# A change to a kernel

A Trainium2 kernel in raw Bass. Each change is traced through the code before it is run; then its result is given, and at the end why.

## The inputs

From the reference program:

~~~python
kernel_name = 'mk_gnn_ffn_d2_gnn_r16_b7a4e7'
~~~

The reference program's inputs, by name, type and shape:

~~~text
x: float32 [6250, 256]
src: int32 [100000]
dst: int32 [100000]
edge_attr_64: float32 [100000, 64]
L0_gnn_W_fc: float32 [256, 256]
L0_gnn_W_e: float32 [64, 256]
L0_gnn_attn_h: float32 [8, 32]
L0_gnn_attn_e: float32 [8, 32]
L0_gnn_attn_t: float32 [8, 32]
L0_gnn_bias: float32 [8, 32]
L0_ffn_sW1: float32 [256, 256]
L0_ffn_sb1: float32 [256]
L0_ffn_sW2: float32 [256, 128]
L0_ffn_sb2: float32 [128]
L0_ffn_sW3: float32 [128, 256]
L0_ffn_sb3: float32 [256]
L0_ffn_eW1: float32 [4, 256, 128]
L0_ffn_eb1: float32 [4, 128]
L0_ffn_eW2: float32 [4, 128, 64]
L0_ffn_eb2: float32 [4, 64]
L0_ffn_eW3: float32 [4, 64, 256]
L0_ffn_eb3: float32 [4, 256]
L0_ffn_gW: float32 [256, 4]
L0_ffn_gb: float32 [4]
L1_gnn_W_src: float32 [256, 256]
L1_gnn_gamma: float32 [256]
L1_gnn_beta: float32 [256]
L1_ffn_router_w: float32 [32, 256]
L1_ffn_router_b: float32 [32]
L1_ffn_W1: float32 [32, 256, 64]
L1_ffn_b1: float32 [32, 64]
L1_ffn_W2: float32 [32, 64, 256]
L1_ffn_b2: float32 [32, 256]
~~~

## The kernel

This version passes the check below. Parts that the changes do not touch are left out, as marked.

~~~python
from contextlib import ExitStack, contextmanager
import concourse.bass as bass
from concourse import mybir
fp32 = mybir.dt.float32
bf16 = mybir.dt.bfloat16
i32 = mybir.dt.int32
u32 = mybir.dt.uint32
ALU = mybir.AluOpType
ACT = mybir.ActivationFunctionType
AX = mybir.AxisListType
P = 125
N, E, D = 6250, 100000, 256
NT = N // P
ES = E // P
KD = D // 128
H0, HD = 8, 32
# ... lines 17 to 22 left out
UT = 16
EPS = 1e-5
SLOPE = 0.2
LOW = -1.0e30
# ... lines 27 to 29 left out
ds = bass.ds
def hold(eng, sem, value, pace):
    eng.wait_ge(sem, value)
    eng.sem_inc(pace, 1)
# ... lines 34 to 47 left out
def program(nc, x, src, dst, edge_attr, W_fc, W_e, attn_h, attn_e, attn_t, bias, sW1, sb1, sW2, sb2, sW3, sb3,
# ... lines 49 to 60 left out
    with ctx:
        def sb(stack, name, shape, dt=fp32):
            return stack.enter_context(nc.sbuf_tensor(name, shape, dt))
# ... lines 64 to 69 left out
        def gather_sem(name):
            return ctx.enter_context(nc.semaphore(name))
# ... lines 72 to 78 left out
                    def _(sp):
                        for one in current[-1][1]:
                            sp.sem_clear(one)
                current.pop()
        def sems(name, n):
            return [sem(f"{name}{k}") for k in range(n)]
        sem.gather = lambda name, n=1: [gather_sem(f"{name}{k}") for k in range(n)]
        pace = {e: ctx.enter_context(nc.semaphore(f"pace_{e}")) for e in ("pe", "act", "dve", "pool", "sp")}
# ... lines 87 to 89 left out
        iota = sb(ctx, "iota", [128, 128])
# ... lines 91 to 98 left out
        RELT = sb(ctx, "RELT", [P, ES])
# ... lines 100 to 102 left out
        with phase(), ExitStack() as s:
            X = sb(s, "X0", [P, NT * D])
            constants(nc, sem, ident, iota, below, ones, epsc)
            embed_nodes(nc, sb, ps, sem, sems, pace, x, W_fc, attn_h, attn_t, X, MEAN, RSTD, ident, epsc, FT, ETD)
        with phase():
            prepare_edges(nc, sb, ps, sem, sems, pace, src, dst, edge_attr, W_e, attn_e, ident, iota, below,
                          ETD, STARTD, PRED, CONTD, RANKD, DEG, RDEG, FIRSTI, RANKI, SRCT, RELT, BASEI)
        with phase(), ExitStack() as s:
            ACC = sb(s, "ACC0", [128, KD * NR])
            attend(nc, sb, ps, sem, sems, pace, FT, PRED, CONTD, ident, iota, SRCT, RELT, BASEI, ACC)
            rank_rows(nc, sb, ps, sem, sems, pace, "a", ident, None, ACC, RSUMD)
        X = sb(ctx, "X", [P, NT * D])
        with phase():
            add_attention(nc, sb, sem, sems, pace, x, RSUMD, RANKI, bias, X)
# ... lines 117 to 119 left out
        with phase(), ExitStack() as s:
            norm_stats(nc, sb, sem, "c", X, MEAN, RSTD, epsc)
            store_normed(nc, sb, sem, sems, pace, X, MEAN, RSTD, XND)
            ACC = sb(s, "ACC1", [128, KD * NR])
            sum_segments(nc, sb, ps, sem, sems, pace, "b", XND, iota, SRCT, RELT, BASEI, ACC)
# ... lines 125 to 131 left out
def constants(nc, sem, ident, iota, below, ones, epsc):
# ... lines 133 to 147 left out
def norm_stats(nc, sb, sem, tag, X, MEAN, RSTD, epsc):
    stats_done, sd_done = sem(f"stats_done_{tag}"), sem(f"sd_done_{tag}")
    with ExitStack() as s:
# ... lines 151 to 153 left out
        with nc.Block() as block:
# ... lines 155 to 167 left out
            def _(act):
                act.wait_ge(stats_done, 1)
                nc.scalar.activation(SD[:, :], MV[:, :, 1], ACT.Sqrt, bias=epsc[0:P, :]).then_inc(sd_done, 1)
def embed_nodes(nc, sb, ps, sem, sems, pace, x, W_fc, attn_h, attn_t, X, MEAN, RSTD, ident, epsc, FT, ETD):
    x_in, w_in = sem("x_in"), sem("w_in")
    with ExitStack() as s:
# ... lines 174 to 179 left out
            def _(sp):
                sp.dma_start(W[:, :, 0:D], W_fc.rearrange("(k p) n -> p k n", p=128)).then_inc(w_in, 16)
                sp.dma_start(AH[:, :], attn_h.rearrange("h d -> (h d)").partition_broadcast(128)).then_inc(w_in, 16)
                sp.dma_start(AT[:, :], attn_t.rearrange("h d -> (h d)").partition_broadcast(128)).then_inc(w_in, 16)
                xv = x.rearrange("(p i) d -> p (i d)", i=NT)
                sp.dma_start(X[0:112, :], xv[0:112, :], max_dma_last_dim=4096).then_inc(x_in, 16)
                sp.dma_start(X[112:P, :], xv[112:P, :], max_dma_last_dim=4096).then_inc(x_in, 16)
                sp.wait_ge(w_in, 48)
                sp.wait_ge(x_in, 32)
            @block.vector
            def _(dve):
                dve.wait_ge(w_in, 48)
                for n, a in enumerate((AH, AT)):
                    for k in range(KD):
                        nc.vector.tensor_tensor(TMP[:, :], W[:, k, 0:D], a[:, :], ALU.mult)
                        dve.drain()
                        nc.vector.tensor_reduce(W[:, k, D + n * H0:D + (n + 1) * H0],
                                                TMP[:, :].rearrange("p (h d) -> p h d", d=HD), AX.X, ALU.add)
                        dve.drain()
# ... lines 199 to 211 left out
        with nc.Block() as block:
            @block.vector
            def _(dve):
                with dve.Fori(0, NT // GT) as g:
                    for k in range(GT):
                        hold(dve, xn_free[k], g + 1, pace["dve"])
                        i = g * GT + k
                        nc.vector.tensor_scalar(xn[k][:, :], X[:, ds(i * D, D)], MEAN[:, ds(i, 1)],
                                                RSTD[:, ds(i, 1)], ALU.subtract, ALU.mult).then_inc(xn_ready[k], 1)
# ... lines 221 to 240 left out
            def _(act):
                for k in range(GT):
                    act.sem_inc(row_free[k], 1)
                with act.Fori(0, NT // GT) as g:
                    for k in range(GT):
                        hold(act, t_ready[k], g + 1, pace["act"])
                        nc.scalar.activation(xnT[k][:, :], pT[k][:, 0:2 * P], ACT.Copy).then_inc(xT_ready[k], 1)
                    for k in range(GT):
                        hold(act, f_ready[k], g + 1, pace["act"])
                        hold(act, stored[k], g * 32 + 32, pace["act"])
                        nc.scalar.activation(row[k][:, :], pF[k][0:P, 0:WX], ACT.Copy).then_inc(row_ready[k], 1)
# ... lines 252 to 266 left out
def prepare_edges(nc, sb, ps, sem, sems, pace, src, dst, edge_attr, W_e, attn_e, ident, iota, below,
                  ETD, STARTD, PRED, CONTD, RANKD, DEG, RDEG, FIRSTI, RANKI, SRCT, RELT, BASEI):
    C = 16
    NCH = ES // C
    with ExitStack() as s:
        V = sb(s, "V", [P, ES * H0])
# ... lines 273 to 276 left out
        with ExitStack() as t:
            QI = sb(t, "QI", [QB, ES // QB, P], i32)
            QF = sb(t, "QF", [QB, ES // QB, P])
            ebuf = [sb(t, f"ebuf{k}", [P, C * DE]) for k in range(2)]
            eT = [sb(t, f"eT{k}", [128, C // 2 * P]) for k in range(2)]
            hotA = [sb(t, f"hotA{k}", [P, C, P], bf16) for k in range(2)]
            hotB = [sb(t, f"hotB{k}", [P, C, NT], bf16) for k in range(2)]
# ... lines 284 to 291 left out
            pS = [ps(t, f"pS{k}", [128, 512]) for k in range(2)]
# ... lines 293 to 338 left out
                def _(pe):
                    pe.wait_ge(prep, 2)
                    for b in range(ES // QB):
                        if b:
                            pe.wait_ge(qc, b)
                        nc.tensor.transpose(pQ[0:P, 0:QB], QF[:, b, :], ident[0:QB, 0:QB]).then_inc(qt, 1)
            e_in, e_free = sems("attr_in", 2), sems("attr_free", 2)
            tr, cp = sems("attr_T", 2), sems("attr_Tcopied", 2)
            sc, sc_free = sems("edge_scores", 2), sems("edge_scores_free", 2)
            hot, hot_free = sems("hot", 2), sems("hot_free", 2)
            ev = edge_attr.rearrange("(p j) d -> p (j d)", j=ES)
            with nc.Block() as block:
                @block.sync
                def _(sp):
                    with sp.Fori(0, NCH // 2) as g:
                        for k in range(2):
                            hold(sp, e_free[k], g + 1, pace["sp"])
                            j = (g * 2 + k) * (C * DE)
                            sp.dma_start(ebuf[k][:, :], ev[:, ds(j, C * DE)]).then_inc(e_in[k], 16)
                @block.tensor
                def _(pe):
# ... lines 360 to 365 stand in the diff
                        for k in range(2):
                            hold(pe, e_in[k], g * 16 + 16, pace["pe"])
                            for m in range(C // 2):
# ... lines 369 to 372 left out
                            hold(pe, hot[k], g + 1, pace["pe"])
                            for m in range(C):
                                last = nc.tensor.matmul(pH[0:P, 0:NT], hotA[k][:, m, :], hotB[k][:, m, :],
                                                        start=False, stop=False, skip_group_check=True)
                            last.then_inc(hot_free[k], 1)
                            hold(pe, cp[k], g + 1, pace["pe"])
                            pe.sem_inc(e_free[k], 1)
                            hold(pe, sc_free[k], g + 1, pace["pe"])
                            for m in range(C // 2):
                                last = nc.tensor.matmul(pS[k][0:P, m * 2 * H0:(m + 1) * 2 * H0],
                                                        eT[k][:, m * P:(m + 1) * P], VB[:, :], start=True, stop=True)
                            last.then_inc(sc[k], 1)
# ... lines 385 to 387 left out
                def _(act):
# ... lines 389 to 401 stand in the diff
                            hold(dve, hot_free[k], g + 1, pace["dve"])
                            for to, a, w in ((hotA, DA, P), (hotB, DB, NT)):
                                last = nc.vector.tensor_tensor(
# ... lines 405 to 412 stand in the diff
            UN = sb(t, "UN", [P, NT])
# ... lines 414 to 437 left out
                def _(pe):
                    pe.wait_ge(tot, 1)
                    for n in range(2):
                        last = nc.tensor.matmul(pQ[0:P, n:n + 1], below[0:P, 0:P], TOT[:, n:n + 1], start=True, stop=True)
                    last.then_inc(pre, 1)
# ... lines 443 to 467 left out
        with ExitStack() as t:
# ... lines 469 to 472 left out
            OFF = sb(t, "OFF", [P, 1])
# ... lines 474 to 484 left out
            with nc.Block() as block:
                @block.gpsimd
                def _(pool):
                    pool.indirect_dma_start(C0[:, :], None, ETD[:, :],
                                            bass.IndirectOffsetOnAxis(ap=DXI[:, 1:2], axis=0)).then_inc(c0_in, 16)
                @block.sync
                def _(sp):
# ... lines 492 to 501 left out
                    sp.dma_start(PRED.rearrange("(p j) h -> p (j h)", j=ES), V[:, :]).then_inc(out_, 16)
                    sp.wait_ge(out_, 32)
                @block.tensor
                def _(pe):
                    pe.wait_ge(rtot, 1)
                    nc.tensor.matmul(pR[0][0:P, 0:1], below[0:P, 0:P], TOTR[:, :], start=True, stop=True).then_inc(rpre, 1)
                    for b in range(ES // QB):
                        pe.wait_ge(rq_done, 1)
                        if b >= 2:
                            pe.wait_ge(rtc, b - 1)
                        nc.tensor.transpose(pR[b % 2][0:P, 0:QB], RQ[:, b, :], ident[0:QB, 0:QB]).then_inc(rt, 1)
                @block.vector
                def _(dve):
                    nc.vector.tensor_tensor(CONT[:, :], DX[:, 1:ES + 1], DX[:, 0:ES], ALU.is_equal).then_inc(c_done, 1)
# ... lines 516 to 525 left out
                    nc.vector.tensor_scalar(RK[:, :], RK[:, :], OFF[:, :], None, ALU.add).then_inc(rk_done, 1)
# ... lines 527 to 531 left out
                    nc.vector.tensor_tensor(V[:, :], V[:, :], F[:, :], ALU.add).then_inc(v_done, 1)
# ... lines 533 to 539 left out
                    for b in range(ES // QB):
                        dve.wait_ge(rt, b + 1)
                        nc.vector.tensor_copy(RELT[:, b * QB:(b + 1) * QB], pR[b % 2][0:P, 0:QB]).then_inc(rtc, 1)
def attend(nc, sb, ps, sem, sems, pace, FT, PRED, CONTD, ident, iota, SRCT, RELT, BASEI, ACC):
    NCH = ES // UT
    SL = 3
    HT = UT // 2
    RW = D + H0
    with ExitStack() as s:
        G = [sb(s, f"G{k}", [P, UT, RW]) for k in range(SL)]
        idx = [sb(s, f"aidx{k}", [P, UT], i32) for k in range(SL)]
        HOT = [sb(s, f"AHOT{k}", [P, UT, P]) for k in range(SL)]
# ... lines 552 to 554 left out
        SC = sb(s, "SCT", [P, H0, UT])
# ... lines 556 to 569 left out
        R = {n: sb(s, f"R_{n}", [H0, UT]) for n in ("pw", "pc", "mn", "d0", "d1", "ta", "sb", "sn", "al", "be", "aw", "an")}
# ... lines 571 to 581 left out
        NBK = 4
# ... lines 583 to 587 left out
            def _(sp):
                cv = CONTD.rearrange("(c m j) -> m c j", m=UT, j=P)
                for h in range(H0):
                    sp.dma_start(CONTU[h * UT:(h + 1) * UT, 0:NCH * P].rearrange("m (c j) -> m c j", j=P), cv).then_inc(ld, 16)
                sp.wait_ge(ld, 16 * H0)
# ... lines 593 to 632 left out
        g_free, idx_ready, pre_free = sem("arows_free"), sem("aidx_ready"), sem("pre_free")
        e_ready, u_ready, v_ready, x_ready = sem("scores_T"), sem("scores_U"), sem("scores_less_max"), sem("scores_exp")
        pen_ready, q_ready, qs_ready = sem("pen_ready"), sem("ends_ready"), sem("ends_by_head")
        xa_ready, xe_ready, s_ready, su_ready = sem("chain_args"), sem("chain_exp"), sem("shares_ready"), sem("shares_U")
        a_ready, at_ready, att_ready = sem("attn_U"), sem("attn_T"), sem("attn_ready")
        hot, hot_free, w_ready = sem("ahot"), sem("ahot_free"), sem("aweighted")
        fc_ready, val_ready = sems("firsts_ready", 2), sems("firsts_done", 2)
        prod, pfree = sems("aprod", NBK), sems("abank_free", NBK)
# ... lines 641 to 645 left out
        with nc.Block() as block:
            @block.gpsimd
            def _(pool):
                def gather(c, k, i, more=True):
                    hold(pool, g_free, c * WG + 1, pace["pool"])
                    nc.gpsimd.tensor_copy(idx[k][:, :], SRCT[:, ds(c * UT, UT)]).then_inc(idx_ready, 1)
# ... lines 652 to 660 left out
            def _(sp):
                pv = PRED.rearrange("(t p) h -> p t h", p=P)
                def load(c, k, i, more=True):
                    hold(sp, pre_free, c + 1, pace["sp"])
                    sp.dma_start(PRE[k][:, :, :], pv[:, ds(c * UT, UT), :]).then_inc(pre_in[k], 16)
                sp.sem_inc(pre_free, SL)
                rotate(sp, NCH, SL, lambda c, k, i: None, load)
            @block.scalar
            def _(act):
                regs = [[act.alloc_register(f"abase{h}_{m}") for m in range(HT)] for h in range(2)]
                acc = ACC[:, :].rearrange("p (c r) -> p c r", c=KD)
                def penalties(c):
                    nc.scalar.activation(CT[:, :], CONTU[:, ds(c * P, P + 1)], ACT.Copy)
                    nc.scalar.activation(PEN[:, :], CONTU[:, ds(c * P, P + 1)], ACT.Identity, bias=LOWC[:, :],
                                         scale=-LOW).then_inc(pen_ready, 1)
                def exponentials(c):
                    hold(act, v_ready, c + 1, pace["act"])
                    nc.scalar.activation(U["ex"][:, :], U["m"][:, :], ACT.Exp).then_inc(x_ready, 1)
                def chain(c):
                    hold(act, xa_ready, c + 1, pace["act"])
                    nc.scalar.activation(XA[:, :, :], XA[:, :, :], ACT.Exp).then_inc(xe_ready, 1)
                def attention(c):
                    hold(act, at_ready, c + 1, pace["act"])
                    nc.scalar.activation(ATT[:, :, :], pV[0:P, 0:128].rearrange("p (h m) -> p h m", m=UT),
                                         ACT.Copy).then_inc(att_ready, 1)
                def first(c, k, i):
                    act.sem_inc(fc_ready[1], 1)
                    for step in (penalties, exponentials, chain, attention):
                        step(c)
                def finish(h, n):
                    hold(act, val_ready[h], n, pace["act"])
                    for j in range(HT):
                        r = act.snap(regs[h][j], min_val=0, max_val=N - 1)
                        nc.scalar.activation(acc[:, :, ds(r, 1)], VAL[h][:, :, j:j + 1], ACT.Copy)
                def rest(c, k, i, more):
                    steps = {0: penalties, 3: exponentials, 9: chain}
                    for h in range(2):
                        act.load(regs[h], BASEI[0:1, ds(c * UT + h * HT, HT)])
                        for j in range(HT):
# ... lines 700 to 703 left out
                            hold(act, prod[b], c * CPB + m // NBK + 1, pace["act"])
# ... lines 705 to 707 left out
                            nc.scalar.activation(LC[h][:, :, j:j + 1], acc[:, :, ds(r, 1)], ACT.Copy)
                            nc.scalar.activation(FC[h][:, :, j:j + 1], sums[:, :, 0:1], ACT.Copy)
                            nc.scalar.activation(acc[:, :, ds(r + 1, P - 1)], sums[:, :, 1:P], ACT.Copy).then_inc(pfree[b], 1)
                        hold(act, pfree[NBK - 1], c * CPB + (h + 1) * (CPB // 2) + 1, pace["act"])
                        act.sem_inc(fc_ready[h], 1)
# ... lines 713 to 722 left out
            def _(pe):
                pe.sem_inc(g_free, SL * WG)
                pe.sem_inc(hot_free, SL)
                for b in range(NBK):
                    pe.sem_inc(pfree[b], 1)
# ... lines 728 to 731 left out
                def ends(c):
                    hold(pe, q_ready, c + 1, pace["pe"])
                    nc.tensor.matmul(pQ[0:H0, 0:6 * UT], HSEL[:, :], Q[:, :, :].rearrange("p q m -> p (q m)"),
                                     start=True, stop=True).then_inc(qs_ready, 1)
                def shares(c):
# ... lines 737 to 742 left out
                    last.then_inc(su_ready, 1)
# ... lines 744 to 749 left out
                def rest(c, k, i, more):
                    steps = {0: scores, 5: ends}
                    hold(pe, hot, c * 2 + 2, pace["pe"])
                    for m in range(UT):
# ... lines 754 to 758 left out
                        hold(pe, pfree[b], c * CPB + m // NBK + 1, pace["pe"])
                        for f in range(KD):
                            last = nc.tensor.matmul(pA[b][:, f * P:(f + 1) * P], G[k][:, m, f * 128:(f + 1) * 128],
                                                    HOT[k][:, m, :], start=True, stop=True)
                        last.then_inc(prod[b], 1)
                        if m % WB == WB - 1:
                            hold(pe, prod[b], c * CPB + m // NBK + 1, pace["pe"])
                            pe.sem_inc(g_free, 1)
                    pe.sem_inc(hot_free, 1)
# ... lines 768 to 772 left out
            def _(dve):
                def scores(c, k, i):
# ... lines 775 to 778 left out
                    dve.sem_inc(pre_free, 1)
                    nc.vector.scalar_tensor_tensor(SC[:, :, :], SC[:, :, :], SLOPE, SC[:, :, :], ALU.mult,
                                                   ALU.max).then_inc(e_ready, 1)
                def onehots(c, k, h):
                    if h == 0:
                        hold(dve, hot_free, c + 1, pace["dve"])
                    nc.vector.tensor_tensor(HOT[k][:, h * HT:(h + 1) * HT, :],
                                            iota[0:P, 0:P].unsqueeze(1).to_broadcast([P, HT, P]),
                                            RELT[:, ds(c * UT + h * HT, HT)].unsqueeze(2).to_broadcast([P, HT, P]),
                                            ALU.is_equal).then_inc(hot, 1)
                def maxima(c):
                    hold(dve, u_ready, c + 1, pace["dve"])
                    hold(dve, pen_ready, c + 1, pace["dve"])
                    nc.vector.tensor_tensor_scan(U["f"][:, :], PEN[:, 0:P], pU[:, 0:P], LOW, ALU.add, ALU.max)
                    nc.vector.tensor_tensor_scan(U["b"][:, ::-1], PEN[:, 1:P + 1][:, ::-1], pU[:, 0:P][:, ::-1], LOW,
                                                 ALU.add, ALU.max)
                    dve.drain()
                    nc.vector.tensor_tensor(U["m"][:, :], U["f"][:, :], U["b"][:, :], ALU.max)
                    dve.drain()
                    nc.vector.tensor_tensor(U["m"][:, :], pU[:, 0:P], U["m"][:, :], ALU.subtract).then_inc(v_ready, 1)
                    nc.vector.tensor_tensor_scan(U["first"][:, :], CT[:, 0:P], CT[:, 0:P], 1.0, ALU.mult, ALU.min)
                def sums(c):
                    hold(dve, x_ready, c + 1, pace["dve"])
                    nc.vector.tensor_tensor_scan(U["fs"][:, :], CT[:, 0:P], U["ex"][:, :], 0.0, ALU.mult, ALU.add)
                    nc.vector.tensor_tensor_scan(U["bs"][:, ::-1], CT[:, 1:P + 1][:, ::-1], U["ex"][:, ::-1], 0.0,
                                                 ALU.mult, ALU.add)
                    dve.drain()
                    for n, v in ((MQ, U["f"][:, P - 1:P]), (SQ, U["fs"][:, P - 1:P]), (FQ, U["b"][:, 0:1]),
# ... lines 807 to 811 left out
                    dve.drain()
                    nc.vector.tensor_tensor(U["m"][:, :], U["m"][:, :], U["bs"][:, :], ALU.add)
                    dve.drain()
                    nc.vector.reciprocal(U["m"][:, :], U["m"][:, :])
                def joint_maxima(c):
                    hold(dve, qs_ready, c + 1, pace["dve"])
                    nc.vector.tensor_copy(QS[:, :, :], pQ[0:H0, 0:6 * UT].rearrange("p (q m) -> p q m", m=UT))
                    dve.drain()
                    nc.vector.tensor_scalar(R["pw"][:, :], QS[:, WQ, :], 1.0, -LOW, ALU.subtract, ALU.mult)
                    nc.vector.tensor_scalar(R["pc"][:, :], QS[:, CQ, :], 1.0, -LOW, ALU.subtract, ALU.mult)
                    nc.vector.tensor_copy(WP[:, 1:UT + 1], QS[:, WQ, :])
# ... lines 823 to 831 left out
                    nc.vector.tensor_tensor(XA[:, 1, :], QS[:, FQ, :], R["mn"][:, :], ALU.subtract)
                    dve.drain()
                    nc.vector.tensor_tensor(XA[:, 2, :], XA[:, 1, :], QS[:, WQ, :], ALU.mult).then_inc(xa_ready, 1)
                    nc.vector.tensor_tensor(U["a"][:, :], U["ex"][:, :], U["m"][:, :], ALU.mult)
                def joint_shares(c):
                    hold(dve, xe_ready, c + 1, pace["dve"])
                    nc.vector.tensor_tensor(R["d0"][:, :], XA[:, 0, :], QS[:, WQ, :], ALU.mult)
                    nc.vector.tensor_tensor(R["d1"][:, :], XA[:, 2, :], QS[:, SQ, :], ALU.mult)
                    nc.vector.tensor_tensor(R["sb"][:, :], XA[:, 1, :], QS[:, GQ, :], ALU.mult)
                    dve.drain()
                    nc.vector.tensor_tensor_scan(TR[:, 1:UT + 1], R["d0"][:, :], R["d1"][:, :], TR[:, 0:1], ALU.mult, ALU.add)
# ... lines 843 to 853 left out
                    nc.vector.tensor_tensor(R["aw"][:, :], R["al"][:, :], WP[:, 0:UT], ALU.mult)
                    dve.drain()
                    nc.vector.tensor_tensor(R["an"][:, :], R["al"][:, :], R["aw"][:, :], ALU.subtract).then_inc(s_ready, 1)
                    nc.vector.tensor_copy(WP[:, 0:1], WP[:, UT:UT + 1])
                def attention(c, k):
                    hold(dve, su_ready, c + 1, pace["dve"])
                    nc.vector.tensor_tensor(BU[:, :], pQ[:, 128:128 + UT], MSEL[:, :], ALU.mult)
                    dve.drain()
                    nc.vector.tensor_reduce(BU1[:, :], BU[:, :], AX.X, ALU.add)
                    dve.drain()
                    nc.vector.scalar_tensor_tensor(U["rest"][:, :], U["first"][:, :], BU1[:, 0:1], U["rest"][:, :],
                                                   ALU.mult, ALU.add)
                    dve.drain()
                    nc.vector.tensor_tensor(U["a"][:, :], U["a"][:, :], U["rest"][:, :], ALU.mult).then_inc(a_ready, 1)
                    nc.vector.tensor_copy(AL[k][:, :, :, :],
                                          pQ[:, 160:160 + 2 * KD * UT].rearrange("p (n f m) -> p n f m", f=KD, m=UT))
                def weight(c, k, n):
                    if n == 0:
                        hold(dve, att_ready, c + 1, pace["dve"])
                    m = n * WB
                    v = G[k][:, m:m + WB, 0:D].rearrange("p m (h d) -> p m h d", d=HD)
                    nc.vector.tensor_tensor(v, v, ATT[:, :, m:m + WB].rearrange("p h m -> p m h").unsqueeze(3)
                                            .to_broadcast([P, WB, H0, HD]), ALU.mult).then_inc(w_ready, 1)
                def firsts(n, k, h):
                    a = slice(h * HT, (h + 1) * HT)
                    hold(dve, fc_ready[h], n, pace["dve"])
                    nc.vector.tensor_tensor(FT1[h][:, :, :], LC[h][:, :, :], AL[k][:, 1, :, a], ALU.mult)
                    dve.drain()
                    nc.vector.tensor_tensor(FT1[h][:, :, :], FT1[h][:, :, :], FC[h][:, :, :], ALU.add)
                    dve.drain()
# ... lines 884 to 920 left out
def sum_segments(nc, sb, ps, sem, sems, pace, tag, TABLE, iota, SRCT, RELT, BASEI, ACC):
    K = 8
# ... lines 923 to 928 stand in the diff
        g_free, idx_ready = sems(f"rows_free_{tag}", 2), sems(f"idx_ready_{tag}", 2)
        hot, prod = sems(f"onehot_{tag}", 2), sems(f"prod_{tag}", K)
        hot_free, pfree = sems(f"onehot_free_{tag}", 2), sems(f"sum_bank_free_{tag}", K)
        with nc.Block() as block:
            @block.gpsimd
            def _(pool):
                with pool.Fori(0, ES // (2 * K)) as g:
                    for k in range(2):
                        hold(pool, g_free[k], g + 1, pace["pool"])
                        nc.gpsimd.tensor_copy(idx[k][:, :], SRCT[:, ds((g * 2 + k) * K, K)]).then_inc(idx_ready[k], 1)
                        hold(pool, idx_ready[k], g + 1, pace["pool"])
                        for m in range(K):
                            pool.indirect_dma_start(G[k][m][:, :], None, TABLE[:, :],
                                                    bass.IndirectOffsetOnAxis(ap=idx[k][:, m:m + 1], axis=0)
                                                    ).then_inc(g_in[k][m], 16)
            @block.tensor
            def _(pe):
                for k in range(2):
                    pe.sem_inc(hot_free[k], 1)
                    pe.sem_inc(g_free[k], 1)
                with pe.Fori(0, ES // (2 * K)) as g:
                    for k in range(2):
                        hold(pe, hot[k], g + 1, pace["pe"])
                        for m in range(K):
                            hold(pe, g_in[k][m], g * 16 + 16, pace["pe"])
                            hold(pe, pfree[m], g * 2 + k + 1, pace["pe"])
                            for c in range(KD):
                                last = nc.tensor.matmul(pA[m][:, c * P:(c + 1) * P], G[k][m][:, c * 128:(c + 1) * 128],
                                                        HOT[k][:, m, :], start=True, stop=True)
                            last.then_inc(prod[m], 1)
# ... lines 959 to 964 stand in the diff
                    dve.sem_inc(pfree[m], 1)
                nc.vector.memset(ACC[:, :], 0.0)
                regs = [dve.alloc_register(f"base_{tag}{m}") for m in range(K)]
                acc = ACC[:, :].rearrange("p (c r) -> p c r", c=KD)
# ... lines 969 to 978 stand in the diff
                            r = dve.snap(regs[m], min_val=0, max_val=N - 1)
                            nc.vector.tensor_tensor(acc[:, :, ds(r, P)], acc[:, :, ds(r, P)],
                                                    pA[m][:, 0:2 * P].rearrange("p (c r) -> p c r", c=KD),
                                                    ALU.add).then_inc(pfree[m], 1)
                            dve.drain()
def rank_rows(nc, sb, ps, sem, sems, pace, tag, ident, weight, ACC, RSUMD):
    K = 5
    with ExitStack() as s:
# ... lines 987 to 993 left out
        with nc.Block() as block:
            @block.scalar
            def _(act):
                v = ACC[:, :].rearrange("p (c r) -> p c r", c=KD)
                for k in range(K):
                    act.sem_inc(t_ready[k], 1)
                with act.Fori(0, NT // K) as g:
                    for k in range(K):
                        hold(act, t_ready[k], g + 1, pace["act"])
                        nc.scalar.activation(col[k][:, :].rearrange("p (c r) -> p c r", c=KD),
                                             v[:, :, ds((g * K + k) * P, P)], ACT.Copy).then_inc(c_ready[k], 1)
            @block.tensor
            def _(pe):
                if weight is not None:
                    pe.wait_ge(w_in, 16)
                with pe.Fori(0, NT // K) as g:
# ... lines 1010 to 1021 left out
            def _(dve):
                for k in range(K):
                    dve.sem_inc(r_ready[k], 1)
                with dve.Fori(0, NT // K) as g:
                    for k in range(K):
                        hold(dve, t_ready[k], g + 2, pace["dve"])
                        hold(dve, r_out[k], g * 16 + 16, pace["dve"])
                        nc.vector.tensor_copy(row[k][:, :], pT[k][0:P, 0:D]).then_inc(r_ready[k], 1)
            @block.sync
            def _(sp):
# ... lines 1032 to 1035 left out
                with sp.Fori(0, NT // K) as g:
# ... lines 1037 to 1041 left out
def add_attention(nc, sb, sem, sems, pace, x, RSUMD, RANKI, bias, X):
    K = 5
    b_in = sem("bias_in")
    with ExitStack() as s:
# ... lines 1046 to 1048 left out
        y_in, y_free, idx_ready = sem.gather("y_in", 2), sems("y_free", 2), sems("yidx_ready", 2)
        with nc.Block() as block:
            @block.sync
            def _(sp):
                xv = x.rearrange("(p i) d -> p (i d)", i=NT)
                sp.dma_start(X[0:112, :], xv[0:112, :], max_dma_last_dim=4096).then_inc(b_in, 16)
                sp.dma_start(X[112:P, :], xv[112:P, :], max_dma_last_dim=4096).then_inc(b_in, 16)
                sp.dma_start(BI[:, :], bias.rearrange("h d -> (h d)").partition_broadcast(P)).then_inc(b_in, 16)
                sp.wait_ge(b_in, 48)
            @block.gpsimd
            def _(pool):
                with pool.Fori(0, NT // (2 * K)) as g:
                    for k in range(2):
                        hold(pool, y_free[k], g + 1, pace["pool"])
                        nc.gpsimd.memset(Y[k][:, :], 0.0).then_inc(idx_ready[k], 1)
                        nc.gpsimd.tensor_copy(idx[k][:, :], RANKI[:, ds((g * 2 + k) * K, K)]).then_inc(idx_ready[k], 1)
                        hold(pool, idx_ready[k], g * 2 + 2, pace["pool"])
# ... lines 1066 to 1070 left out
            def _(dve):
# ... lines 1072 to 1074 left out
                with dve.Fori(0, NT // (2 * K)) as g:
# ... lines 1076 to 1092 left out
            def _(dve):
                with dve.Fori(0, NT // 2) as g:
                    for k in range(2):
                        hold(dve, n_out[k], g * 16 + 16, pace["dve"])
                        i = g * 2 + k
                        nc.vector.tensor_scalar(row[k][:, :], X[:, ds(i * D, D)], MEAN[:, ds(i, 1)],
                                                RSTD[:, ds(i, 1)], ALU.subtract, ALU.mult).then_inc(n_ready[k], 1)
            @block.sync
            def _(sp):
                for k in range(2):
                    sp.sem_inc(n_out[k], 16)
                with sp.Fori(0, NT // 2) as g:
                    for k in range(2):
                        hold(sp, n_ready[k], g + 1, pace["sp"])
                        sp.dma_start(xv[:, ds(g * 2 + k, 1), :].rearrange("p o d -> p (o d)"),
                                     row[k][:, :]).then_inc(n_out[k], 16)
                for k in range(2):
                    sp.wait_ge(n_out[k], 16 * (NT // 2 + 1))
def gated_experts(nc, sb, ps, sem, sems, pace, sW1, sb1, sW2, sb2, sW3, sb3, eW1, eb1, eW2, eb2, eW3, eb3, gW, gb,
                  X, MEAN, RSTD, ident, ones):
    NB = NG * EH2 // 128
    with ExitStack() as s:
# ... lines 1115 to 1145 left out
        xn_ready, t_ready, x_ready = sem("fxn_ready"), sem("fxT_psum"), sem("fxT_ready")
# ... lines 1147 to 1182 left out
            def _(pool):
                nc.gpsimd.memset(E2[:, :, :], 0.0).then_inc(w_set, 1)
                nc.gpsimd.memset(SEL[:, :, :], 1.0).then_inc(w_pad, 1)
                pool.wait_ge(w_pad, 1)
                nc.gpsimd.affine_select(out=SEL[:, :, :], in_=SEL[:, :, :], compare_op=ALU.is_ge, fill=0.0, base=0,
                                        pattern=[[128, NB], [1, 128]], channel_multiplier=-EH2).then_inc(w_pad, 1)
                pool.wait_ge(w_pad, 2)
                nc.gpsimd.affine_select(out=SEL[:, :, :], in_=SEL[:, :, :], compare_op=ALU.is_ge, fill=0.0, base=EH2 - 1,
                                        pattern=[[-128, NB], [-1, 128]], channel_multiplier=EH2)
        NGR = NT // GT
        with nc.Block() as block:
# ... lines 1194 to 1266 left out
            def _(act):
                def normed(g, k):
                    hold(act, t_ready, g + 1, pace["act"])
                    nc.scalar.activation(xT[k][:, :, :].rearrange("p c (k q) -> p k c q", q=P),
                                         pT[:, 0:GT * KD * P].rearrange("p (k c q) -> p k c q", c=KD, q=P),
                                         ACT.Copy).then_inc(x_ready, 1)
# ... lines 1273 to 1373 left out
def mean_layer(nc, sb, ps, sem, sems, pace, RSUMD, RANKI, RDEG, gamma, beta, X, MEAN, RSTD, ident, epsc):
    K = 5
    with ExitStack() as s:
# ... lines 1377 to 1381 left out
        SC = sb(s, "SC", [128, KD])
        SH = sb(s, "SH", [128, KD])
# ... lines 1384 to 1389 left out
        w_in, y_in, y_free, idx_ready = sem("bn_w_in"), sem.gather("my_in", 2), sems("my_free", 2), sems("midx_ready", 2)
        x_ready, z_ready, t_ready, b_read = (sems("mxn_ready", K), sems("mz_ready", K), sems("mz_T", K),
# ... lines 1392 to 1394 left out
            def _(sp):
                sp.dma_start(GA[:, :], gamma.rearrange("(k p) -> p k", p=128), allow_slow_non_contiguous=True).then_inc(w_in, 16)
                sp.dma_start(BE[:, :], beta.rearrange("(k p) -> p k", p=128), allow_slow_non_contiguous=True).then_inc(w_in, 16)
                sp.wait_ge(w_in, 32)
# ... lines 1399 to 1433 left out
            def _(act):
                with act.Fori(0, NT // K) as g:
                    for m in range(K):
                        hold(act, t_ready[m], g + 1, pace["act"])
                        nc.scalar.activation(Z[:, :, ds((g * K + m) * P, P)],
                                             pT[m][:, 0:2 * P].rearrange("p (c q) -> p c q", c=KD), ACT.Copy).then_inc(b_read[m], 1)
# ... lines 1440 to 1468 left out
            def _(act):
                act.wait_ge(agg, 1)
                nc.scalar.activation(SC[:, :], SH[:, :], ACT.Sqrt, bias=epsc[:, :]).then_inc(sq, 1)
        zr_ready, zt_ready, zx_done = sems("zr_ready", K), sems("zT_psum", K), sems("z_added", K)
        with nc.Block() as block:
            @block.scalar
            def _(act):
                for m in range(K):
                    act.sem_inc(zt_ready[m], 1)
                with act.Fori(0, NT // K) as g:
                    for m in range(K):
                        hold(act, zt_ready[m], g + 1, pace["act"])
                        for c in range(KD):
                            last = nc.scalar.activation(zr[m][:, c, :], Z[:, c, ds((g * K + m) * P, P)], ACT.Relu,
                                                        bias=SH[:, c:c + 1], scale=SC[:, c:c + 1])
# ... lines 1484 to 1496 left out
            def _(dve):
                with dve.Fori(0, NT // K) as g:
                    for m in range(K):
                        hold(dve, zt_ready[m], g + 2, pace["dve"])
                        v = X[:, ds((g * K + m) * D, D)]
                        nc.vector.tensor_tensor(v, v, pT[m][0:P, 0:D], ALU.add).then_inc(zx_done[m], 1)
def top_experts(nc, sb, ps, sem, sems, pace, router_w, router_b, W1, b1, W2, b2, X, MEAN, RSTD, ident, iota, ones, out):
    with ExitStack() as s:
# ... lines 1505 to 1529 left out
        xn_ready, t_ready, x_ready, l_ready, oh_ready, ot_ready, ot_copied = (
# ... lines 1531 to 1554 left out
            def _(pool):
                nc.gpsimd.memset(OFFM[:, :, :], LOW).then_inc(o_set, 1)
                pool.wait_ge(o_set, 1)
                nc.gpsimd.affine_select(out=OFFM[:, :, :], in_=OFFM[:, :, :], compare_op=ALU.not_equal, fill=0.0, base=0,
                                        pattern=[[-1, NE], [0, EH]], channel_multiplier=1)
            @block.tensor
            def _(pe):
                pe.wait_ge(w_in, 16 * 13)
                for c in range(KD):
                    last = nc.tensor.transpose(pT[:, c * NE:(c + 1) * NE], RWN[:, c * 128:(c + 1) * 128], ident[0:NE, 0:NE])
                last.then_inc(rt, 1)
            @block.vector
            def _(dve):
                dve.wait_ge(rt, 1)
                nc.vector.tensor_copy(RW[:, :, :], pT[:, 0:KD * NE].rearrange("p (c e) -> p c e", e=NE))
        with nc.Block() as block:
# ... lines 1571 to 1603 left out
            def _(act):
# ... lines 1605 to 1609 left out
                def rest(g, k, more):
                    for b in range(HB):
# ... lines 1612 to 1614 left out
                        nc.scalar.activation(hid[:, b, :], pH[b % 4][:, 0:GC], ACT.Relu,
                                             bias=MB1[:, b:b + 1]).then_inc(h_read[b % 4], 1)
# ... lines 1617 to 1708 left out
~~~

## The check

Each version is built for the chip and then run in the instruction-level simulator with its race detector on. The run must end, and the outputs must be finite and agree with the reference within bounds. A version can fail by a data race, a semaphore race, a deadlock, NaN or inf, wrong values, a read of memory that it has not written, or a refusal by the build. The simulator fills memory that was never written with NaN and refuses most reads of bytes that still belong to an earlier tile.

## Change 1, to the kernel above

~~~diff
--- before.py
+++ after.py
@@ -360,6 +360,7 @@
                     for k in range(2):
                         pe.sem_inc(e_free[k], 1)
                         pe.sem_inc(hot_free[k], 1)
+                        pe.sem_inc(sc_free[k], 1)
                     nc.tensor.matmul(pH[0:P, 0:NT], ZB[0:P, 0:P], ZB[0:P, 0:NT], start=True, stop=False,
                                      skip_group_check=True)
                     with pe.Fori(0, NCH // 2) as g:
@@ -389,13 +390,13 @@
                     with act.Fori(0, NCH // 2) as g:
                         for k in range(2):
                             hold(act, tr[k], g + 1, pace["act"])
-                            hold(act, sc_free[k], g + 1, pace["act"])
                             nc.scalar.activation(eT[k][:, 0:4 * P], pE[k][:, 0:4 * P], ACT.Copy)
                             nc.scalar.activation(eT[k][:, 4 * P:8 * P], pX[k][:, 0:4 * P], ACT.Copy).then_inc(cp[k], 1)
+                            hold(act, sc[k], g + 1, pace["act"])
+                            nc.scalar.activation(V[:, ds((g * 2 + k) * (C * H0), C * H0)], pS[k][0:P, 0:C * H0],
+                                                 ACT.Copy).then_inc(sc_free[k], 1)
                 @block.vector
                 def _(dve):
-                    for k in range(2):
-                        dve.sem_inc(sc_free[k], 1)
                     with dve.Fori(0, NCH // 2) as g:
                         for k in range(2):
                             j = (g * 2 + k) * C
@@ -405,8 +406,6 @@
                                     to[k][:, :, :], iota[0:P, 0:w].unsqueeze(1).to_broadcast([P, C, w]),
                                     a[:, ds(j, C)].unsqueeze(2).to_broadcast([P, C, w]), ALU.is_equal)
                             last.then_inc(hot[k], 1)
-                            hold(dve, sc[k], g + 1, pace["dve"])
-                            nc.vector.tensor_copy(V[:, ds(j * H0, C * H0)], pS[k][0:P, 0:C * H0]).then_inc(sc_free[k], 1)
             tot, pre = sem("node_totals"), sem("node_prefix")
             INC = sb(t, "INC", [P, 2, NT])
             NEQ = sb(t, "NEQ", [P, NT])
@@ -923,6 +922,8 @@
     with ExitStack() as s:
         G = [[sb(s, f"G{tag}{k}_{m}", [P, D]) for m in range(K)] for k in range(2)]
         HOT = [sb(s, f"HOT{tag}{k}", [P, K, P]) for k in range(2)]
+        OFF = [sb(s, f"OFF{tag}{k}", [P, K, P]) for k in range(2)]
+        NREL = [sb(s, f"NREL{tag}{k}", [P, K]) for k in range(2)]
         idx = [sb(s, f"idx{tag}{k}", [P, K], i32) for k in range(2)]
         pA = [ps(s, f"pA{tag}{m}", [128, 512]) for m in range(K)]
         g_in = [sem.gather(f"rows_in_{tag}{k}", K) for k in range(2)]
@@ -959,6 +960,18 @@
                         hold(pe, prod[K - 1], g * 2 + k + 1, pace["pe"])
                         pe.sem_inc(hot_free[k], 1)
                         pe.sem_inc(g_free[k], 1)
+            @block.scalar
+            def _(act):
+                with act.Fori(0, ES // (2 * K)) as g:
+                    for k in range(2):
+                        nc.scalar.activation(NREL[k][:, :], RELT[:, ds((g * 2 + k) * K, K)], ACT.Copy, scale=-1.0)
+                        act.drain()
+                        for m in range(K):
+                            nc.scalar.activation(OFF[k][:, m, :], iota[0:P, 0:P], ACT.Abs, bias=NREL[k][:, m:m + 1])
+                        act.drain()
+                        hold(act, hot_free[k], g + 1, pace["act"])
+                        nc.scalar.activation(HOT[k][:, :, :], OFF[k][:, :, :], ACT.Relu, bias=1.0,
+                                             scale=-1.0).then_inc(hot[k], 1)
             @block.vector
             def _(dve):
                 for m in range(K):
@@ -969,10 +982,6 @@
                 with dve.Fori(0, ES // (2 * K)) as g:
                     for k in range(2):
                         t = (g * 2 + k) * K
-                        hold(dve, hot_free[k], g + 1, pace["dve"])
-                        nc.vector.tensor_tensor(HOT[k][:, :, :], iota[0:P, 0:P].unsqueeze(1).to_broadcast([P, K, P]),
-                                                RELT[:, ds(t, K)].unsqueeze(2).to_broadcast([P, K, P]),
-                                                ALU.is_equal).then_inc(hot[k], 1)
                         dve.load(regs, BASEI[0:1, ds(t, K)])
                         for m in range(K):
                             hold(dve, prod[m], g * 2 + k + 1, pace["dve"])
~~~

### Trace

1. The hunks in order.
 - Hunk 1, `prepare_edges`, tensor queue: adds `pe.sem_inc(sc_free[k], 1)` for k = 0, 1.
 - Hunk 2, scalar queue: drops `hold(act, sc_free[k], ...)` before the `eT[k]` copies. Adds a hold on `sc[k]` and the copy `pS[k]` -> `V`, incrementing `sc_free[k]`. Vector loses its initial increments of `sc_free`.
 - Hunk 3, vector queue: loses the hold on `sc[k]` and its `V` copy.
 - Hunk 4, `sum_segments`: new SBUF buffers `OFF` [P, 8, P] and `NREL` [P, 8], two of each.
 - Hunk 5: a new scalar block builds `HOT[k]` from `iota` and `RELT` and increments `hot[k]`.
 - Hunk 6: the vector loop loses the hold on `hot_free[k]`, the `is_equal` into `HOT[k]` and its `then_inc(hot[k], 1)`.

2. Can `eT[k]` be overwritten while score matmuls read it? At g=0 nothing has read it. At g=1, k=0 the scalar queue has already passed `hold(act, sc[0], 1)` in trip 0, and `last.then_inc(sc[k], 1)` sits on the eighth matmul. The Trainium skill's TensorE page states that matmuls complete in program order, so all eight reads have ended. The same holds at g=12 (value 12 passed) and g=24. The removed hold is replaced.

3. Is `pS[k]` safe between engines? PE holds `sc_free[k]` at g+1: value 1 comes from its own increment, value 2 from the scalar copy of trip 0. The copy starts only after `sc[k]` = g+1. Each `pS` tile is 512 fp32, a full bank. The copied width is C*H0 = 128, and the matmuls fill m*16 to (m+1)*16 for m = 0..7, also 128. The last V slice starts at 49*128 = 6272 and ends at 6400 = 800*8, the width of `V`. Nothing is open here.

4. Does the first half deadlock? Scalar at k=0 posts `cp[0]`, then waits on `sc[0]`. PE needs `hot[0]` (vector, from `hot_free[0]` = 1), `cp[0]` and `sc_free[0]` = 1, all obtainable, and posts `sc[0]`. Scalar then moves to `tr[1]`. There is no cycle. Vector now waits only for `hot_free[k]`, which still guards `hotA` and `hotB`. Two engines increment `sc_free`, but the scalar increment follows PE's wait for value 1, so the order is fixed.

5. The new one-hot values: `NREL` = -rel, `OFF` = |iota - rel|, `HOT` = relu(1 - OFF). For integers this is 1 at equality and 0 elsewhere, also for rel outside 0..124. Every buffer is written before it is read: `NREL` then drain, `OFF` for m = 0..7 then drain, then `HOT`. Reuse of `OFF[0]` in trip 1 comes after the drain of round k=1. Operands are fp32 in SBUF, and the bias is a [P,1] column or the constant 1.0. Whether the builder takes 1.0 as an immediate bias is not printed, and no fault is assumed.

6. Do `HOT[k]` and its semaphores close? Scalar holds `hot_free[k]` at 1, 2, ..., 50; PE supplies 1 first and one after each `prod[K - 1]` wait. PE holds `hot[k]` at g+1. The last trip is g = 49, with column (99)*8 = 792 to 800 of `RELT`. That closes. Added space is 2*(4000*... ) per partition: 8*125*4 = 4000 bytes per `OFF`, so 8000 plus 64 bytes in total, which is small.

7. What did the removed vector instruction carry besides `HOT`? The vector queue is now:
 - `dve.sem_inc(pfree[m], 1)` eight times,
 - `nc.vector.memset(ACC[:, :], 0.0)`, with no increment,
 - register allocation and the `Fori` entry,
 - `dve.load(regs, BASEI[...])`,
 - `hold(dve, prod[0], 1, ...)`,
 - `tensor_tensor(acc[:, :, ds(r, P)], acc[:, :, ds(r, P)], pA[0]..., ALU.add)`.
 The first add reads and writes bytes that the memset writes. The `dve.drain()` in the loop stands after each add, so none precedes the first.

8. Is there an indirect order? Before the change it was: memset, then `is_equal` with `then_inc(hot[0])` on the in-order vector engine, PE's hold on `hot[0]`, matmul, `prod[0]`, vector's hold on `prod[0]`, add. An increment by a later vector instruction covered the memset. Now `hot[0]` comes from scalar, which depends on `RELT`, `iota` and `hot_free[0]`. `prod[0]` also depends on the gathered rows from pool and on `pfree[0]`. The `pfree` increments are sequencer operations that stand before the memset. Nothing that vector waits on follows the memset's completion.

9. Does queue order alone suffice? The Trainium skill's VectorE page says the per-op pipeline flush does not make a same-engine read-after-write safe without a semaphore, an intervening op or a drain. The hold and the `pace` increment are sequencer work, and the PSUM page of the Trainium skill says such an increment is no completion signal. The register load is not shown to wait for the vector datapath either. So the memset of `ACC` and the first add are unordered, in read and in write. Later adds are separated by the drains.

10. Weighing: hunks 1 to 3 hold up, and the scalar one-hot arithmetic is exact. The missing order between `memset(ACC)` and the first accumulate at g=0, k=0, m=0 is in the program's structure on every schedule, so a race detector should report it on the first call of `sum_segments`. Even if the numbers came out right by timing, the forecast is a data race on `ACC`.

Verdict before the run: it fails with a data race (chance of passing: 9 in 100).

### Result

The version failed with a data race.

~~~text
RaceCondition: Single-core race (core 0)
READ(ACC1) without proper synchronization with prior op WRITE(ACC1) which is DVE instruction #4803, but this READ is only synchronized with DVE instructions through #4802.
Prior Instruction I-7174 : DVE Memset out=[dt.float32@ACC1_set:[[12750, 128], [1, 12750]]] mode=Const constant=0 
Current Instruction I-7195 : DVE TensorTensor out=[dt.float32@ACC1_set:R[DVE_tmp_7198][[12750, 128], [6375, 2], [1, 125]]] in=[dt.float32@ACC1_set:R[DVE_tmp_7198][[12750, 128], [6375, 2], [1, 125]], dt.float32@pAb0_set:[[512, 128], [1, 250]]] op=AluOpType.add  update:S[sum_bank_free_b0]++1
~~~

## Trying a fix

Steps 7 to 9 found it: I-7174, DVE instruction #4803, is `nc.vector.memset(ACC[:, :], 0.0)`, and I-7195, synchronized only through #4802, is the first add into `ACC1`. A drain behind the memset orders both while the one-hots stay on the scalar queue.

~~~diff
--- before.py
+++ after.py
@@ -978,4 +978,5 @@
                     dve.sem_inc(pfree[m], 1)
                 nc.vector.memset(ACC[:, :], 0.0)
+                dve.drain()
                 regs = [dve.alloc_register(f"base_{tag}{m}") for m in range(K)]
                 acc = ACC[:, :].rearrange("p (c r) -> p c r", c=KD)
~~~

The drain holds vector until the memset has ended, so the add's read and write of `ACC` follow it in every call of `sum_segments`; later adds already have drains. No count or space changes, and vector posts the `pfree` increments before the drain, so no deadlock arises. What remains is a fault behind the first add: `OFF`, `NREL` and `HOT` reuse looks closed through the scalar drains and `hot_free`. A pass is likely. Chance of passing: 93 in 100.

The patched version passed the check.

The run confirms that the one added drain removes the reported race and that no second fault shows in the check; the patched version was not run on a chip. The patch cures the fault and undoes no line of the change. The reuse of `OFF`, `NREL` and `HOT` passed only together with the rest.

## Why change 1 failed

The deciding rule, from the VectorE page and the message, is that queue order alone does not order a same-engine read after write. Before the change, the `is_equal` into `HOT[k]` protected the pair twice: by that page's measurement on a chip as an op between memset and add, and through its increment of `hot[k]`, which led back to vector by way of `prod[m]`.

Harm on a chip is unclear and not run: the measured tile case was stale only in the writer's last columns, and the first `r` is not printed.

The trace in hindsight. The forecast was right, and steps 7 and 8 decided it. The message bears out the read that step 9 calls unordered; it does not speak of the write.

One citation in step 9 is inexact: "without a semaphore, an intervening op or a drain". The VectorE page's third item is `NEURON_RT_DBG_FORCE_STRICT_ORDERING=1`; the drain's effect is stated on the PSUM page, by which a drain waits for the engine to go fully idle.

The recounts hold: 6272 to 6400 for `V`, 50 trips, columns 792 to 800, and 8000 plus 64 bytes. Step 5's doubt about `bias=1.0` is settled, since the build accepted it: the message comes from the run. Steps 2 to 4 rest partly on left-out PE lines around `pE` and `pX`; the patched version keeps hunks 1 to 3 as they were, and it passed.

To carry over. When an instruction with an increment leaves an engine's queue, check which earlier uncounted writes on that queue, such as a memset, were ordered only through that instruction. Name the semaphore or drain that now stands before their first reader.
